# A change to a kernel

A Trainium2 kernel in Tile for eight cores. Each change is traced through the code before it is run; then its result is given, and at the end why.

## The inputs

From the reference program:

~~~python
kernel_name = 'mk_vit_tower_postln_d1_tok_img256_r4_00addf'
~~~

The reference program's inputs, by name, type and shape, before any split over the cores:

~~~text
x: bfloat16 [4, 64, 128, 64]
L0_tok_W: bfloat16 [64, 1152]
L0_attn_Wq: bfloat16 [64, 64]
L0_attn_bq: bfloat16 [64]
L0_attn_Wk: bfloat16 [64, 64]
L0_attn_bk: bfloat16 [64]
L0_attn_Wv: bfloat16 [64, 64]
L0_attn_bv: bfloat16 [64]
L0_attn_Wo: bfloat16 [64, 64]
L0_attn_bo: bfloat16 [64]
L0_ffn_sW1: bfloat16 [64, 64]
L0_ffn_sb1: bfloat16 [64]
L0_ffn_sW2: bfloat16 [64, 128]
L0_ffn_sb2: bfloat16 [128]
L0_ffn_sW3: bfloat16 [128, 64]
L0_ffn_sb3: bfloat16 [64]
L0_ffn_eW1: bfloat16 [4, 64, 128]
L0_ffn_eb1: bfloat16 [4, 128]
L0_ffn_eW2: bfloat16 [4, 128, 64]
L0_ffn_eb2: bfloat16 [4, 64]
L0_ffn_eW3: bfloat16 [4, 64, 64]
L0_ffn_eb3: bfloat16 [4, 64]
L0_ffn_gW: bfloat16 [64, 4]
L0_ffn_gb: bfloat16 [4]
~~~

## The kernel

This version passes the check below.

~~~python
import numpy as np
import ml_dtypes
import concourse.bass as bass
from concourse import mybir
F32 = mybir.dt.float32
BF = mybir.dt.bfloat16
I32 = mybir.dt.int32
AF = mybir.ActivationFunctionType
OP = mybir.AluOpType
AX = mybir.AxisListType
ET = mybir.EngineType
GROUPS = [list(range(8))]
SAFE = float((4 * 36) ** 2)
NC = 1184
def input_shard_spec():
    return {"x": (("core_a", "core_b"), None, None, "hbm")}
def _consts():
    c = np.zeros((128, NC), np.float32)
    c[:, 0:128] = np.eye(128)
    for q in range(2):
        r = slice(64 * q, 64 * q + 64)
        cen = np.eye(64) - 1.0 / 64
        c[r, 128 + 64 * q : 192 + 64 * q] = 1.0 / 64
        c[r, 256:320] = cen
        c[r, 320 + 64 * q : 384 + 64 * q] = cen
    f = np.arange(9)[:, None]
    l = np.arange(16)[None, :]
    ang = 2 * np.pi * f * l / 16
    d = np.concatenate([np.cos(ang), -np.sin(ang)], 0) / 4
    for g in range(2):
        c[32 * g : 32 * g + 18, 448:464] = d
    for h in range(4):
        for e in range(16):
            c[16 * h + e, 464 + 32 * h + e] = 1
            c[32 * h + e, 736 + h] = 1
        c[32 * h + 16 : 32 * h + 18, 740] = 1
        c[32 * h : 32 * h + 32, 741 + h % 2] = 1
    c[0:64, 592:656] = np.eye(64)
    c[0:64, 656:720] = np.eye(64)
    t = np.where(np.arange(4)[None, :] < np.arange(4)[:, None], -1e-37, 0.0)
    t[np.arange(4), np.arange(4)] = 3e38
    c[:, 720:736] = t.reshape(1, 16)
    return c.astype(ml_dtypes.bfloat16)
def kernel(tc, ins, outs):
    nc = tc.nc
    out = outs[0]
    x = ins["x"]
    g_ = lambda n: ins["L0_" + n][(slice(None),) * len(ins["L0_" + n].shape)]
    cdram = nc.inline_tensor(_consts(), name="vt_consts")
    with (
        tc.sbuf_pool(name="sb", bufs=1) as sb,
        tc.sbuf_pool(name="wk", bufs=2) as wk,
        tc.sbuf_pool(name="pt", bufs=3) as ptp,
        tc.psum_pool(name="psS", bufs=2) as psS,
        tc.psum_pool(name="psA", bufs=2) as psA,
        tc.psum_pool(name="psM", bufs=2) as psM,
        nc.allow_non_contiguous_dma(reason="small weight layouts"),
        nc.allow_low_precision(reason="bf16 operands"),
    ):
        mm = nc.tensor.matmul
        startup = tc.manual_schedule(engines={ET.PE, ET.Activation, ET.DVE})
        startup.__enter__()
        nc.scalar.preload_act_table_set("natural_log_exp_and_others")
        Wt = sb.tile([128, 32, 64], BF, name="Wt")
        wr = g_("tok_W").rearrange("(g o) (r c) -> g r o c", g=2, c=64)
        dft = sb.tile([128, 16], BF, name="dft")
        xt = sb.tile([128, 72, 32], BF, name="xt")
        cst = sb.tile([128, NC], BF, name="cst")
        wq = sb.tile([64, 3, 64], BF, name="wq")
        bcol = sb.tile([64, 4], BF, name="bcol")
        col = lambda nm: g_(nm).rearrange("(c u) -> c u", u=1)
        nc.sync.dma_start(out=Wt[0:18], in_=wr[0])
        nc.scalar.dma_start(out=Wt[32:50], in_=wr[1])
        nc.sync.dma_start(out=dft[:], in_=cdram[:, 448:464])
        nc.gpsimd.dma_start(out=cst[:, 464:743], in_=cdram[:, 464:743])
        for g in range(2):
            nc.sync.dma_start(out=xt[64 * g : 64 * g + 64, 0:64, :], in_=x[0, :, 64 * g : 64 * g + 64, :])
        nc.gpsimd.dma_start(out=bcol[:, 0:1], in_=col("attn_bq"))
        nc.gpsimd.dma_start(out=bcol[:, 1:2], in_=col("attn_bk"))
        for k, nm in enumerate(("attn_Wq", "attn_Wk", "attn_Wv")):
            nc.sync.dma_start(out=wq[:, k], in_=g_(nm)[:, :])
        bvb = sb.tile([128, 64], BF, name="bvb")
        nc.gpsimd.dma_start(out=bvb[:], in_=g_("attn_bv").partition_broadcast(128))
        nc.gpsimd.dma_start(out=bcol[:, 2:3], in_=col("attn_bo"))
        nc.sync.dma_start(out=cst[:, 0:448], in_=cdram[:, 0:448])
        warm = sb.tile([128, 512], BF, name="warm")
        nc.vector.memset(warm[:], 0.0)
        ident = cst[:, 0:128]
        VAR = cst[:, 128:256]
        CEN = cst[:, 256:320]
        CENB = cst[:, 320:448]
        EH = cst[0:64, 464:592]
        E2 = cst[0:64, 592:720]
        EYE = cst[0:64, 592:656]
        TIE = cst[:, 720:736]
        SEL = cst[:, 736:740]
        eps = sb.tile([128, 1], F32, name="eps")
        nc.vector.memset(eps[:], 1e-5)
        ones1 = sb.tile([1, 128], BF, name="ones1")
        nc.vector.memset(ones1[:], 1.0)
        pid = nc.vector.partition_id()
        pair, other = pid // 2, (pid + 1) % 2
        wo = sb.tile([64, 4, 32], BF, name="wo")
        nc.gpsimd.memset(wo[:], 0.0)
        V = [sb.tile([128, 2, 2, 4, 32], BF, name=f"V{s}") for s in range(2)]
        for s in range(2):
            nc.gpsimd.memset(V[s][:], 1.0)
        nc.sync.dma_start(out=wo[:, :, 0:16], in_=g_("attn_Wo").rearrange("o (h d) -> o h d", h=4))
        gW = sb.tile([128, 2, 2, 4], BF, name="gW")
        eW1 = sb.tile([128, 2, 4, 128], BF, name="eW1")
        sW1 = sb.tile([128, 2, 64], BF, name="sW1")
        sW2 = sb.tile([128, 2, 128], BF, name="sW2")
        W3 = sb.tile([128, 5, 64], BF, name="W3")
        gb = sb.tile([1, 2, 2, 4], BF, name="gb")
        b1r = sb.tile([4, 128], BF, name="b1r")
        b2r = sb.tile([2, 128], BF, name="b2r")
        sb2r = sb.tile([1, 128], BF, name="sb2r")
        b3 = sb.tile([1, 6, 64], BF, name="b3")
        eW2 = sb.tile([128, 4, 64], BF, name="eW2")
        for t in (W3, gW, eW1, sW1, sW2):
            nc.gpsimd.memset(t[:], 0.0)
        lo, hi = slice(0, 64), slice(64, 128)
        for e in range(2):
            nc.sync.dma_start(
                out=W3[64 * e : 64 * e + 64, e:4:2, :], in_=g_("ffn_eW3").rearrange("(p e) h o -> e h p o", p=2)[e]
            )
        nc.sync.dma_start(out=W3[:, 4, :], in_=g_("ffn_sW3")[:, :])
        nc.sync.dma_start(out=b3[:, 0:4, :], in_=g_("ffn_eb3").rearrange("(u e) o -> u e o", u=1))
        nc.sync.dma_start(out=b3[:, 4, :], in_=g_("ffn_sb3").rearrange("(u e) -> u e", u=1))
        nc.sync.dma_start(out=gW[lo, 0, 0, :], in_=g_("ffn_gW")[:, :])
        nc.sync.dma_start(out=gb[:, 0, 0, :], in_=g_("ffn_gb").rearrange("(u e) -> u e", u=1))
        nc.sync.dma_start(out=eW1[lo, 0], in_=g_("ffn_eW1").rearrange("e f h -> f e h"))
        nc.sync.dma_start(out=sW1[lo, 0, :], in_=g_("ffn_sW1")[:, :])
        nc.sync.dma_start(out=bcol[:, 3:4], in_=col("ffn_sb1"))
        nc.sync.dma_start(out=b1r[:], in_=g_("ffn_eb1"))
        nc.sync.dma_start(out=b2r[:], in_=g_("ffn_eb2").rearrange("(p e) h -> p (e h)", p=2))
        nc.sync.dma_start(out=sb2r[:], in_=g_("ffn_sb2").rearrange("(u e) -> u e", u=1))
        nc.sync.dma_start(out=eW2[:], in_=g_("ffn_eW2").rearrange("e h g -> h e g"))
        nc.sync.dma_start(out=sW2[lo, 0, :], in_=g_("ffn_sW2")[:, :])
        nc.gpsimd.tensor_copy(b3[:, 5], b3[:, 4])
        nc.gpsimd.tensor_copy(gW[hi, 0, 1], gW[lo, 0, 0])
        nc.gpsimd.tensor_scalar(gW[:, 1], gW[:, 0], -1.0, None, OP.mult)
        nc.gpsimd.tensor_copy(gb[:, 0, 1], gb[:, 0, 0])
        nc.gpsimd.tensor_scalar(gb[:, 1], gb[:, 0], -1.0, None, OP.mult)
        nc.gpsimd.tensor_copy(eW1[hi, 1], eW1[lo, 0])
        nc.gpsimd.tensor_copy(sW1[hi, 1], sW1[lo, 0])
        nc.gpsimd.tensor_copy(sW2[hi, 1], sW2[lo, 0])
        pwarm = psS.tile([128, 2, 512], F32, name="S")
        for _ in range(6):
            mm(pwarm[:, 0], lhsT=warm[:, 0:128], rhs=warm[:], start=True, stop=True)
        Weff = sb.tile([128, 16, 64], BF, name="Weff")
        pw = [psM.tile([128, 512], F32, name="m") for g in range(2)]
        for oo in range(32):
            for d in range(2):
                for g in range(2):
                    mm(
                        pw[g][64 * d : 64 * d + 64, oo * 16 : oo * 16 + 16],
                        lhsT=Wt[32 * g : 32 * g + 18, oo, :],
                        rhs=dft[32 * g : 32 * g + 18, :],
                        start=True,
                        stop=True,
                    )
        wv_out = Weff[:].rearrange("p l (g o) -> p g o l", g=2)
        nc.vector.tensor_copy(wv_out[:, 0], pw[0][:].rearrange("p (o l) -> p o l", l=16))
        nc.scalar.copy(wv_out[:, 1], pw[1][:].rearrange("p (o l) -> p o l", l=16))
        nc.vector.tensor_copy(xt[0:64, 64:72, :], xt[64:128, 0:8, :])
        nc.vector.tensor_copy(xt[64:128, 64:72, :], xt[64:128, 63:64, :].to_broadcast([64, 8, 32]))
        for _ in range(2):
            mm(pwarm[:, 0], lhsT=warm[:, 0:128], rhs=warm[:], start=True, stop=True)
        pT = psS.tile([128, 2, 512], F32, name="S")
        for q in range(2):
            r = slice(64 * q, 64 * q + 64)
            mm(pT[r, 0, 0:128], lhsT=wq[:, 0], rhs=EH, start=True, stop=True)
            mm(pT[r, 0, 128:256], lhsT=wq[:, 1], rhs=EH, start=True, stop=True)
        WT = sb.tile([128, 256], BF, name="WT")
        nc.scalar.copy(WT[:], pT[:, 0, 0:256])
        WvoT = sb.tile([128, 128], BF, name="WvoT")
        bqk = sb.tile([128, 7], F32, name="bqk")
        WqT, WkT, WvT, WoT = WT[:, 0:128], WT[:, 128:256], WvoT[:, 0:64], WvoT[:, 64:128]
        ph = [psA.tile([128, 512], F32, name="acc") for g in range(2)]
        for l in range(16):
            for q in range(2):
                for g in range(2):
                    t0 = l + 8 * q
                    mm(
                        ph[g][64 * q : 64 * q + 64, 0:128],
                        lhsT=Weff[64 * g : 64 * g + 64, l, :],
                        rhs=xt[64 * g : 64 * g + 64, t0 : t0 + 49 : 16, :],
                        start=l == 0,
                        stop=l == 15,
                    )
        hc = sb.tile([128, 32, 2, 4], BF, name="hc")
        hr = sb.tile([128, 32, 2, 4], BF, name="hr")
        for g in range(2):
            src = ph[g][:, 0:128].rearrange("p (m v) -> p m v", m=4)
            nc.vector.tensor_scalar(hc[:, :, g].rearrange("p v m -> p m v"), src, 1e4, -1e4, OP.min, OP.max)
        hcf = hc[:].rearrange("p v g m -> p (v g m)")
        hrf = hr[:].rearrange("p v g m -> p (v g m)")
        mm(pT[:, 0, 384:385], lhsT=EH, rhs=bcol[:, 0:1], start=True, stop=True)
        mm(pT[:, 0, 385:386], lhsT=EH, rhs=bcol[:, 1:2], start=True, stop=True)
        nc.vector.tensor_copy(bqk[:, 0:2], pT[:, 0, 384:386])
        nc.vector.tensor_copy(bqk[:, 5:7], cst[:, 741:743])
        nc.vector.tensor_tensor(bqk[:, 3:5], bqk[:, 5:7], bqk[:, 0:1].to_broadcast([128, 2]), OP.mult)
        nc.vector.tensor_tensor(bqk[:, 1:2], bqk[:, 1:2], cst[:, 740:741], OP.add)
        hall = sb.tile([128, 8, 256], BF, name="hall")
        with tc.collective(replica_groups=GROUPS, shared_outs=[hall[:]], sems=1) as cc:
            (recv,) = cc.sems
            inc = cc.remote_dma_broadcast_einops(hall[:], hcf, remote_sem=recv, repeat="R p f -> S p R f")
            cc.wait_inc(recv, inc, acquire=[hall[:]])
        QT = sb.tile([128, 2, 2, 2, 128], BF, name="QT")
        KT = [sb.tile([128, 2, 2, 128], BF, name=f"KT{s}") for s in range(2)]
        def project(w, h, tile_view):
            for q in range(2):
                mm(tile_view(q), lhsT=w[64 * q : 64 * q + 64, :], rhs=h[64 * q : 64 * q + 64, :], start=True, stop=True)
        pq = psS.tile([128, 2, 512], F32, name="S")
        pk = [psM.tile([128, 256], F32, name="m") for q in range(2)]
        project(WqT, hcf, lambda q: pq[:, q, 0:256])
        project(WkT, hcf, lambda q: pk[q][:])
        def evac_q(eng, b, i):
            c = slice(128 * b, 128 * b + 128)
            if eng is nc.scalar:
                nc.scalar.activation(
                    QT[:, i, b], pq[:, :, c], AF.Identity, bias=bqk[:, 3 + i : 4 + i], scale=bqk[:, 5 + i : 6 + i]
                )
            else:
                nc.vector.tensor_scalar(
                    QT[:, i, b], pq[:, :, c], bqk[:, 5 + i : 6 + i], bqk[:, 3 + i : 4 + i], OP.mult, OP.add
                )
        def evac_k(s, q, src):
            nc.vector.tensor_scalar(
                KT[s][:, :, q, :], src.rearrange("p (b t) -> p b t", b=2), bqk[:, 1:2], None, OP.add
            )
        evac_q(nc.scalar, 0, 0)
        evac_q(nc.scalar, 0, 1)
        evac_k(0, 0, pk[0][:])
        for i in range(2):
            evac_q(nc.vector, 1, i)
        evac_k(0, 1, pk[1][:])
        for q in range(2):
            mm(pT[64 * q : 64 * q + 64, 0, 256:320], lhsT=wq[:, 2], rhs=EYE, start=True, stop=True)
        nc.vector.tensor_copy(WvT, pT[:, 0, 256:320])
        def project_v(s, h):
            pv = [psM.tile([128, 2, 64], F32, name="m") for q in range(2)]
            for b in range(2):
                for q in range(2):
                    r = slice(64 * q, 64 * q + 64)
                    mm(pv[q][:, b], lhsT=h[r, b * 128 : b * 128 + 128], rhs=WvT[r, :], start=True, stop=True)
            for q in range(2):
                nc.vector.tensor_tensor(
                    V[s][:, q, :, :, 0:16],
                    pv[q][:].rearrange("p b (h d) -> p b h d", h=4),
                    bvb[:].rearrange("p (h d) -> p h d", h=4).unsqueeze(1).to_broadcast([128, 2, 4, 16]),
                    OP.add,
                )
        def scores(S, b, s, q, kb, i):
            for j in range(2):
                r = slice(64 * j, 64 * j + 64)
                mm(
                    S[:, j, i * 256 : i * 256 + 256],
                    lhsT=KT[s][r, kb, q, :],
                    rhs=QT[r, i, b].rearrange("p q t -> p (q t)"),
                    start=True,
                    stop=True,
                )
        def av(acc, P, s, q, kb, heads, first, last):
            for h in heads:
                mm(
                    acc[32 * h : 32 * h + 32, 0:256],
                    lhsT=V[s][:, q, kb, h, :],
                    rhs=P[:, h // 2, (h % 2) * 256 : (h % 2) * 256 + 256],
                    start=first,
                    stop=last,
                )
        TILES = [(s, q, kb) for s in range(2) for q in range(2) for kb in range(2)]
        def new_s(b, t):
            S = psS.tile([128, 2, 512], F32, name="S")
            scores(S, b, *TILES[t], 0)
            return S
        def do_exp(S):
            P = ptp.tile([128, 2, 512], BF, name="P")
            nc.scalar.activation(P[:], S[:], AF.Exp, scale=0.25)
            return P
        SHUF = [16 + (i % 16) for i in range(32)]
        flat = out.rearrange("b t o -> (b t o)").rearrange("(r b p f) -> b p r f", r=8, b=2, p=128)
        def tail(b, A):
            last = b == 1
            den = wk.tile([128, 256], F32, name="den")
            nc.vector.stream_shuffle(den[:], A[:, 0:256], SHUF)
            rec = wk.tile([128, 256], F32, name="rec")
            if last:
                nc.scalar.activation(rec[:], den[:], AF.Ln)
                nc.scalar.activation(rec[:], rec[:], AF.Exp, scale=-1.0)
            else:
                nc.vector.reciprocal(rec[:], den[:])
            yield 0
            aT = wk.tile([128, 256], BF, name="aT")
            nc.vector.tensor_tensor(aT[:], A[:, 0:256], rec[:], OP.mult)
            for q in range(2):
                r = slice(64 * q, 64 * q + 64)
                mm(A[r, 256:384], lhsT=WoT, rhs=aT[:, q * 128 : q * 128 + 128], start=True, stop=False)
                mm(A[r, 256:384], lhsT=CEN[r, :], rhs=hrf[r, b * 128 : b * 128 + 128], start=False, stop=True)
            zs = wk.tile([128, 128], BF, name="zs")
            nc.vector.tensor_copy(zs[:], A[:, 256:384])
            sq = wk.tile([128, 128], BF, name="sq")
            nc.vector.tensor_tensor(sq[:], zs[:], zs[:], OP.mult)
            yield 1
            mm(A[:, 384:512], lhsT=VAR, rhs=sq[:], start=True, stop=True)
            lnv = wk.tile([128, 128], F32, name="lnv")
            nc.scalar.activation(lnv[:], A[:, 384:512], AF.Ln, bias=eps[:])
            rstd = wk.tile([128, 128], BF, name="rstd")
            nc.scalar.activation(rstd[:], lnv[:], AF.Exp, scale=-0.5)
            yT = wk.tile([128, 128], BF, name="yT")
            nc.vector.tensor_tensor(yT[:], zs[:], rstd[:], OP.mult)
            yield 2
            lg = A[:, 0:16]
            mm(lg, lhsT=yT[:], rhs=gW[:].rearrange("p s q e -> p (s q e)"), start=True, stop=False)
            mm(lg, lhsT=ones1[:], rhs=gb[:].rearrange("p s q e -> p (s q e)"), start=False, stop=True)
            mm(A[:, 128:256], lhsT=sW1[:].rearrange("p q h -> p (q h)"), rhs=yT[:], start=True, stop=True)
            h1 = [wk.tile([128, 2, 256], BF, name=f"h1{p}") for p in range(2)]
            m1v = []
            for p in range(2):
                if last:
                    m1 = psS.tile([128, 2, 512], F32, name="S")
                    m1v += [m1[:, e, 0:256] for e in range(2)]
                else:
                    m1 = psM.tile([128, 2, 256], F32, name="m")
                    m1v += [m1[:, e] for e in range(2)]
                for e in range(2):
                    for q in range(2):
                        mm(
                            m1v[2 * p + e][:, 128 * q : 128 * q + 128],
                            lhsT=eW1[:, q, 2 * p + e, :],
                            rhs=yT[:],
                            start=True,
                            stop=True,
                        )
            def evac1(k):
                dst = h1[k // 2][:, k % 2]
                if last and k < 2:
                    nc.scalar.activation(dst, m1v[k], AF.Relu, bias=b12[:, k : k + 1])
                else:
                    nc.vector.tensor_scalar(dst, m1v[k], b12[:, k : k + 1], 0.0, OP.add, OP.max)
            sh1 = wk.tile([128, 128], BF, name="sh1")
            lgs = wk.tile([128, 2, 4], F32, name="lgs")
            nc.vector.tensor_copy(lgs[:], A[:, 0:8].rearrange("p (q e) -> p q e", q=2))
            nmx = wk.tile([128, 2], F32, name="nmx")
            nc.vector.tensor_reduce(nmx[:], A[:, 8:16].rearrange("p (q e) -> p q e", q=2), AX.X, OP.min)
            nc.vector.tensor_scalar(sh1[:], A[:, 128:256], b12[:, 7:8], 0.0, OP.add, OP.max)
            bc = lambda t: t[:].unsqueeze(2).to_broadcast([128, 2, 4])
            t1 = wk.tile([128, 2, 4], F32, name="t1")
            nc.vector.tensor_tensor(t1[:], lgs[:], bc(nmx), OP.add)
            dl = wk.tile([128, 2, 4, 4], F32, name="dl")
            nc.vector.tensor_tensor(
                dl[:],
                lgs[:].unsqueeze(2).to_broadcast([128, 2, 4, 4]),
                lgs[:].unsqueeze(3).to_broadcast([128, 2, 4, 4]),
                OP.subtract,
            )
            evac1(0)
            ex = wk.tile([128, 2, 4], F32, name="ex")
            nc.scalar.activation(ex[:], t1[:], AF.Exp)
            evac1(1)
            bt = wk.tile([128, 2, 16], F32, name="bt")
            nc.vector.tensor_tensor(
                bt[:],
                dl[:].rearrange("p q a b -> p q (a b)"),
                TIE.unsqueeze(1).to_broadcast([128, 2, 16]),
                OP.is_gt,
            )
            evac1(2)
            rk = wk.tile([128, 2, 4], F32, name="rk")
            nc.vector.tensor_reduce(rk[:], bt[:].rearrange("p q (a b) -> p q a b", a=4), AX.X, OP.add)
            sm = wk.tile([128, 2], F32, name="sm")
            nc.vector.tensor_reduce(sm[:], ex[:], AX.X, OP.add)
            yield 3
            evac1(3)
            rs = wk.tile([128, 2], F32, name="rs")
            nc.vector.reciprocal(rs[:], sm[:])
            h2 = [wk.tile([128, 256], BF, name=f"h2{p}") for p in range(2)]
            m2 = []
            for p in range(2):
                m2.append(psM.tile([128, 256], F32, name="m"))
                for e in range(2):
                    mm(m2[p][64 * e : 64 * e + 64], lhsT=eW2[:, 2 * p + e, :], rhs=h1[p][:, e], start=True, stop=True)
            if last:
                ms = psS.tile([128, 2, 512], F32, name="S")[:, 0, 0:256]
            else:
                ms = A[:, 0:256]
            for q in range(2):
                mm(ms[:, 128 * q : 128 * q + 128], lhsT=sW2[:, q, :], rhs=sh1[:], start=True, stop=True)
            t2 = wk.tile([128, 2, 4], F32, name="t2")
            if last:
                nc.scalar.activation(h2[0][:], m2[0][:], AF.Relu, bias=b12[:, 4:5])
            else:
                nc.vector.tensor_scalar(h2[0][:], m2[0][:], b12[:, 4:5], 0.0, OP.add, OP.max)
            nc.vector.scalar_tensor_tensor(t2[:], ex[:], -1.0, bc(rs), OP.add, OP.mult)
            eu = wk.tile([128, 2, 4], F32, name="eu")
            nc.scalar.activation(eu[:], t2[:], AF.Exp)
            nc.vector.tensor_scalar(h2[1][:], m2[1][:], b12[:, 5:6], 0.0, OP.add, OP.max)
            us = wk.tile([128, 2, 4], F32, name="us")
            nc.vector.scalar_tensor_tensor(us[:], rk[:], 2.0, eu[:], OP.is_lt, OP.mult)
            sh2 = wk.tile([128, 256], BF, name="sh2")
            s2 = wk.tile([128, 2], F32, name="s2")
            r2 = wk.tile([128, 2], F32, name="r2")
            wg = wk.tile([128, 2, 4], F32, name="wg")
            if last:
                nc.scalar.activation(sh2[:], ms, AF.Relu, bias=b12[:, 6:7])
                nc.vector.tensor_reduce(s2[:], us[:], AX.X, OP.add)
            else:
                nc.vector.tensor_reduce(s2[:], us[:], AX.X, OP.add)
                nc.vector.tensor_scalar(sh2[:], ms, b12[:, 6:7], 0.0, OP.add, OP.max)
            nc.vector.reciprocal(r2[:], s2[:])
            nc.vector.tensor_tensor(wg[:], us[:], bc(r2), OP.mult)
            yield 4
            prod = [wk.tile([128, 4, 64], BF, name=f"prod{q}") for q in range(2)]
            for q in range(2):
                m3 = psM.tile([128, 4, 64], F32, name="m")
                t = slice(q * 128, q * 128 + 128)
                mm(
                    m3[:].rearrange("p e f -> p (e f)"),
                    lhsT=ones1[:],
                    rhs=b3c[:, 0:4].rearrange("p e f -> p (e f)"),
                    start=True,
                    stop=False,
                )
                for p in range(2):
                    mm(
                        m3[:, 2 * p : 2 * p + 2].rearrange("p e f -> p (e f)"),
                        lhsT=h2[p][:, t],
                        rhs=W3c[:, 2 * p : 2 * p + 2].rearrange("p e f -> p (e f)"),
                        start=False,
                        stop=p == 1,
                    )
                if last and q == 0:
                    for e in range(4):
                        nc.scalar.activation(prod[q][:, e], m3[:, e], AF.Copy, scale=wg[:, q, e : e + 1])
                else:
                    nc.vector.tensor_tensor(
                        prod[q][:], m3[:], wg[:, q].unsqueeze(2).to_broadcast([128, 4, 64]), OP.mult
                    )
            z2 = A[:, 256:384]
            mm(z2, lhsT=yT[:], rhs=CENB, start=True, stop=False)
            mm(z2, lhsT=ones1[:], rhs=b3c[:, 4:6].rearrange("p e f -> p (e f)"), start=False, stop=False)
            z2q = [A[:, 256 + 64 * q : 320 + 64 * q] for q in range(2)]
            for q in range(2):
                mm(z2q[q], lhsT=sh2[:, q * 128 : q * 128 + 128], rhs=W3c[:, 4], start=False, stop=False)
            yield 5
            for q in range(2):
                for e in range(4):
                    mm(z2q[q], lhsT=ident, rhs=prod[q][:, e], start=False, stop=q == 1 and e == 3)
            mine = wk.tile([128, 2, 64], BF, name="mine")
            ss = wk.tile([128, 2], F32, name="ss")
            zc = wk.tile([128, 2, 64], F32, name="zc")
            junk = wk.tile([128, 64], F32, name="junk")
            nc.vector.tensor_copy(zc[:].rearrange("p q f -> p (q f)"), z2)
            for q in range(2):
                nc.vector.scalar_tensor_tensor(
                    junk[:], zc[:, q], 1.0, zc[:, q], OP.mult, OP.mult, accum_out=ss[:, q : q + 1]
                )
            yield 6
            l2 = wk.tile([128, 2], F32, name="l2")
            nc.scalar.activation(l2[:], ss[:], AF.Ln, bias=eps[:], scale=1.0 / 64)
            rd = wk.tile([128, 2], F32, name="rd")
            nc.scalar.activation(rd[:], l2[:], AF.Exp, scale=-0.5)
            for q in range(2):
                eng = nc.vector if last else nc.gpsimd
                eng.tensor_scalar(mine[:, q], zc[:, q], rd[:, q : q + 1], None, OP.mult)
            every = wk.tile([128, 8, 128], BF, name="every")
            with tc.collective(replica_groups=GROUPS, shared_outs=[every[:]], sems=1) as cc:
                (recv,) = cc.sems
                inc = cc.remote_dma_broadcast_einops(
                    every[:], mine[:].rearrange("p q f -> p (q f)"), remote_sem=recv, repeat="R p f -> S p R f"
                )
                cc.wait_inc(recv, inc, acquire=[every[:]])
            nc.sync.dma_start(out=flat[b], in_=every[:])
        acc = [None, None]
        hooks = {}
        queue = [(b, t) for b in range(2) for t in range(8)]
        S = {}
        P = {}
        def new_tile(n):
            S[n] = new_s(*queue[n])
            scores(S[n], queue[n][0], *TILES[queue[n][1]], 1)
        def run(pre):
            new_tile(0)
            new_tile(1)
            startup.__exit__(None, None, None)
            pre()
            for n in range(16):
                b, t = queue[n]
                P[n] = do_exp(S[n])
                if acc[b] is None:
                    acc[b] = psA.tile([128, 512], F32, name="acc")
                if n + 2 < 16:
                    new_tile(n + 2)
                av(acc[b], P[n], *TILES[t], range(4), t == 0, t == 7)
                for f in hooks.get(n, ()):
                    f()
        hp = sb.tile([128, 256], BF, name="hp")
        def partner_k():
            nc.vector.tensor_copy(
                hp[:],
                hall[:]
                .rearrange("p (b s) f -> p b s f", s=2)[:, bass.ds(pair, 1), bass.ds(other, 1), :]
                .rearrange("p a b f -> p (a b f)"),
            )
            pk1 = [psM.tile([128, 256], F32, name="m") for q in range(2)]
            project(WkT, hp[:], lambda q: pk1[q][:])
            for q in range(2):
                evac_k(1, q, pk1[q][:])
        sqs = [sb.tile([128, 4, 128], BF, name=f"sqs{k}") for k in range(4)]
        flag = sb.tile([1, 1], I32, name="flag")
        def squares(k, src):
            v = src.rearrange("p b q t -> p (b q) t")
            nc.vector.tensor_tensor(sqs[k][:], v, v, OP.mult)
        nrm = sb.tile([128, 2, 4], BF, name="nrm")
        mxr = sb.tile([8, 1], BF, name="mxr")
        mxs = sb.tile([1, 8], F32, name="mxs")
        pn = []
        def check1():
            pn.append(psM.tile([128, 512], F32, name="m"))
            for blk in range(4):
                for i in range(2):
                    mm(pn[0][:, 4 * blk : 4 * blk + 4], lhsT=sqs[i][:, blk], rhs=SEL, start=i == 0, stop=i == 1)
            for k in range(2):
                for blk in range(4):
                    c = 16 + 4 * (4 * k + blk)
                    mm(pn[0][:, c : c + 4], lhsT=sqs[2 + k][:, blk], rhs=SEL, start=True, stop=True)
            nc.vector.tensor_reduce(nrm[:, 0], pn[0][:, 0:16].rearrange("p (t h) -> p h t", h=4), AX.X, OP.max)
            nc.vector.tensor_reduce(nrm[:, 1], pn[0][:, 16:48].rearrange("p (t h) -> p h t", h=4), AX.X, OP.max)
        def check2():
            mm(pn[0][0:8, 64:192], lhsT=nrm[:].rearrange("p a h -> p (a h)"), rhs=ident, start=True, stop=True)
            nc.vector.tensor_reduce(mxr[:], pn[0][0:8, 64:192], AX.X, OP.max)
        def check3():
            mm(pn[0][0:1, 192:200], lhsT=mxr[:], rhs=ident[0:8, 0:8], start=True, stop=True)
            nc.vector.tensor_copy(mxs[:], pn[0][0:1, 192:200])
            pr = sb.tile([1, 4], F32, name="pr")
            nc.vector.tensor_tensor(pr[:], mxs[:, 0:4], mxs[:, 4:8], OP.mult)
            pr2 = sb.tile([1, 4], F32, name="pr2")
            nc.vector.tensor_scalar(pr2[:], pr[:], SAFE, None, OP.is_le)
            nc.vector.tensor_reduce(flag[:], pr2[:], AX.X, OP.min)
        b12 = sb.tile([128, 8], F32, name="b12")
        W3c = sb.tile([128, 5, 64], BF, name="W3c")
        b3c = sb.tile([1, 6, 64], BF, name="b3c")
        def ffn_prep():
            pb = psM.tile([128, 8], F32, name="m")
            mm(pb[:, 0:4], lhsT=b1r[:], rhs=ident[0:4, 0:4], start=True, stop=True)
            mm(pb[:, 4:6], lhsT=b2r[:], rhs=ident[0:2, 0:2], start=True, stop=True)
            mm(pb[:, 6:7], lhsT=sb2r[:], rhs=ones1[:, 0:1], start=True, stop=True)
            mm(pb[:, 7:8], lhsT=E2, rhs=bcol[:, 3:4], start=True, stop=True)
            nc.vector.tensor_copy(b12[:], pb[:])
            for t, tc_, n, p in ((W3, W3c, 5, 128), (b3, b3c, 6, 1)):
                mean = sb.tile([p, n], F32, name=f"mean{n}")
                nc.vector.tensor_reduce(mean[:], t[:], AX.X, OP.add)
                nc.vector.scalar_tensor_tensor(
                    tc_[:], mean[:].unsqueeze(2).to_broadcast([p, n, 64]), -1.0 / 64, t[:], OP.mult, OP.add
                )
        def fallback():
            for b in range(2):
                for q2 in range(2):
                    mxp = wk.tile([128, 4, 2, 2], F32, name="fmx")
                    for s in range(2):
                        for h in range(4):
                            f = psM.tile([128, 512], F32, name="m")
                            r = slice(64 * (h // 2), 64 * (h // 2) + 64)
                            mm(
                                f[:],
                                lhsT=QT[r, h % 2, b, q2, :],
                                rhs=KT[s][r].rearrange("p b q t -> p (b q t)"),
                                start=True,
                                stop=True,
                            )
                            nc.vector.tensor_reduce(mxp[:, h, s], f[:].rearrange("p (b c) -> p b c", b=2), AX.X, OP.max)
                    mx = wk.tile([128, 4], F32, name="fm")
                    nc.vector.tensor_reduce(mx[:], mxp[:].rearrange("p h s u -> p h (s u)"), AX.X, OP.max)
                    hi = wk.tile([128, 4, 32], BF, name="fhi")
                    nc.vector.memset(hi[:], 0.0)
                    nc.vector.tensor_scalar(hi[:, :, 16], mx[:], -1.0, None, OP.mult)
                    nc.vector.scalar_tensor_tensor(hi[:, :, 17], mx[:], -1.0, hi[:, :, 16], OP.mult, OP.subtract)
                    f = psM.tile([128, 128], F32, name="m")
                    mm(f[:], lhsT=hi[:].rearrange("p h e -> p (h e)"), rhs=ident, start=True, stop=True)
                    for i in range(2):
                        nc.vector.scalar_tensor_tensor(
                            QT[:, i, b, q2], f[:], bqk[:, 5 + i : 6 + i], QT[:, i, b, q2], OP.mult, OP.add
                        )
            for t, (s, q, kb) in enumerate(TILES):
                p = ptp.tile([128, 2, 512], BF, name="P")
                for i in range(2):
                    for j in range(2):
                        f = psM.tile([128, 256], F32, name="m")
                        r = slice(64 * j, 64 * j + 64)
                        mm(f[:], lhsT=KT[s][r, kb, q, :], rhs=QT[r, i, 0].rearrange("p q t -> p (q t)"), start=True, stop=True)
                        nc.scalar.activation(p[:, j, i * 256 : i * 256 + 256], f[:], AF.Exp, scale=0.25)
                av(acc[0], p, s, q, kb, range(4), t == 0, t == 7)
            for n in (8, 9):
                for i in range(2):
                    scores(S[n], queue[n][0], *TILES[queue[n][1]], i)
        def first():
            project_v(0, hcf)
            po = psM.tile([128, 65], F32, name="m")
            mm(po[:, 0:64], lhsT=wo[:].rearrange("p a b -> p (a b)"), rhs=CEN[0:64, :], start=True, stop=True)
            mm(po[:, 64:65], lhsT=E2, rhs=bcol[:, 2:3], start=True, stop=True)
            nc.vector.tensor_copy(WoT, po[:, 0:64])
            nc.vector.tensor_copy(bqk[:, 2:3], po[:, 64:65])
            for g in range(2):
                src = ph[g][:, 0:128].rearrange("p (m v) -> p m v", m=4)
                nc.vector.tensor_scalar(hr[:, :, g].rearrange("p v m -> p m v"), src, bqk[:, 2:3], None, OP.add)
        ok = []
        def load_flag():
            ok.append(nc.values_load(flag[:], engines=[ET.PE, ET.Activation, ET.DVE], min_val=0, max_val=1))
        def guard():
            with tc.If(ok[0] < 1):
                fallback()
        tA = []
        def step():
            if not tA:
                tA.append(tail(0, acc[0]))
            next(tA[0], None)
        hooks[0] = [partner_k]
        hooks[2] = [
            lambda: project_v(1, hp[:]),
            lambda: [squares(k, v) for k, v in enumerate((QT[:, 0], QT[:, 1], KT[0][:], KT[1][:]))],
        ]
        hooks[3] = [check1]
        hooks[4] = [check2]
        hooks[5] = [check3]
        hooks[6] = [load_flag, ffn_prep]
        hooks[7] = [guard] + [step] * 8
        run(first)
        tB = tail(1, acc[1])
        next(tB)
        step()
        for _ in range(2):
            next(tB, None)
            step()
        for _ in range(10):
            step()
            next(tB, None)
~~~

## The check

Each version is built for the chip and then run in the instruction-level simulator with its race detector on. The run must end, and the outputs must be finite and agree with the reference within bounds. A version can fail by a data race, a semaphore race, a deadlock, NaN or inf, wrong values, a read of memory that it has not written, or a refusal by the build. The simulator fills memory that was never written with NaN and refuses most reads of bytes that still belong to an earlier tile. Tile gives a tile its slot at its first write; tiles of one tag take their slots in the order in which the code first writes them, while other ready work may be reordered; a deadlock over slots is found when the kernel is built.

## Change 1, to the kernel above

~~~diff
--- before.py
+++ after.py
@@ -146,7 +146,7 @@
         nc.gpsimd.tensor_copy(sW1[hi, 1], sW1[lo, 0])
         nc.gpsimd.tensor_copy(sW2[hi, 1], sW2[lo, 0])
         pwarm = psS.tile([128, 2, 512], F32, name="S")
-        for _ in range(6):
+        for _ in range(9):
             mm(pwarm[:, 0], lhsT=warm[:, 0:128], rhs=warm[:], start=True, stop=True)
         Weff = sb.tile([128, 16, 64], BF, name="Weff")
         pw = [psM.tile([128, 512], F32, name="m") for g in range(2)]
@@ -165,8 +165,6 @@
         nc.scalar.copy(wv_out[:, 1], pw[1][:].rearrange("p (o l) -> p o l", l=16))
         nc.vector.tensor_copy(xt[0:64, 64:72, :], xt[64:128, 0:8, :])
         nc.vector.tensor_copy(xt[64:128, 64:72, :], xt[64:128, 63:64, :].to_broadcast([64, 8, 32]))
-        for _ in range(2):
-            mm(pwarm[:, 0], lhsT=warm[:, 0:128], rhs=warm[:], start=True, stop=True)
         pT = psS.tile([128, 2, 512], F32, name="S")
         for q in range(2):
             r = slice(64 * q, 64 * q + 64)
@@ -231,14 +229,10 @@
                 KT[s][:, :, q, :], src.rearrange("p (b t) -> p b t", b=2), bqk[:, 1:2], None, OP.add
             )
         evac_q(nc.scalar, 0, 0)
-        evac_q(nc.scalar, 0, 1)
         evac_k(0, 0, pk[0][:])
-        for i in range(2):
-            evac_q(nc.vector, 1, i)
-        evac_k(0, 1, pk[1][:])
+        evac_q(nc.vector, 0, 1)
         for q in range(2):
             mm(pT[64 * q : 64 * q + 64, 0, 256:320], lhsT=wq[:, 2], rhs=EYE, start=True, stop=True)
-        nc.vector.tensor_copy(WvT, pT[:, 0, 256:320])
         def project_v(s, h):
             pv = [psM.tile([128, 2, 64], F32, name="m") for q in range(2)]
             for b in range(2):
@@ -274,27 +268,31 @@
         TILES = [(s, q, kb) for s in range(2) for q in range(2) for kb in range(2)]
         def new_s(b, t):
             S = psS.tile([128, 2, 512], F32, name="S")
+            if t >= 2 or b:
+                mm(S[:, 0, 0:256], lhsT=warm[:, 0:128], rhs=warm[:, 0:256], start=True, stop=True)
             scores(S, b, *TILES[t], 0)
             return S
-        def do_exp(S):
+        def do_exp(S, halves=False):
             P = ptp.tile([128, 2, 512], BF, name="P")
-            nc.scalar.activation(P[:], S[:], AF.Exp, scale=0.25)
+            for c in (slice(0, 256), slice(256, 512)) if halves else (slice(0, 512),):
+                nc.scalar.activation(P[:, :, c], S[:, :, c], AF.Exp, scale=0.25)
             return P
-        SHUF = [16 + (i % 16) for i in range(32)]
+        U = [sb.tile([128, 8, 32], BF, name=f"U{b}") for b in range(2)]
+        for b in range(2):
+            nc.gpsimd.memset(U[b][:], 0.0)
         flat = out.rearrange("b t o -> (b t o)").rearrange("(r b p f) -> b p r f", r=8, b=2, p=128)
         def tail(b, A):
             last = b == 1
-            den = wk.tile([128, 256], F32, name="den")
-            nc.vector.stream_shuffle(den[:], A[:, 0:256], SHUF)
-            rec = wk.tile([128, 256], F32, name="rec")
-            if last:
-                nc.scalar.activation(rec[:], den[:], AF.Ln)
-                nc.scalar.activation(rec[:], rec[:], AF.Exp, scale=-1.0)
-            else:
-                nc.vector.reciprocal(rec[:], den[:])
+            T = wk.tile([128, 8, 32], F32, name="T")
+            nc.vector.transpose(T[:].rearrange("p k r -> p (k r)"), A[:, 0:256])
+            rec = wk.tile([128, 8], F32, name="rec")
+            nc.vector.reciprocal(rec[:], T[:, :, 16])
+            nc.vector.tensor_tensor(
+                U[b][:, :, 0:16], T[:, :, 0:16], rec[:].unsqueeze(2).to_broadcast([128, 8, 16]), OP.mult
+            )
+            aT = wk.tile([128, 256], BF, name="aT")
+            nc.vector.transpose(aT[:], U[b][:].rearrange("p k r -> p (k r)"))
             yield 0
-            aT = wk.tile([128, 256], BF, name="aT")
-            nc.vector.tensor_tensor(aT[:], A[:, 0:256], rec[:], OP.mult)
             for q in range(2):
                 r = slice(64 * q, 64 * q + 64)
                 mm(A[r, 256:384], lhsT=WoT, rhs=aT[:, q * 128 : q * 128 + 128], start=True, stop=False)
@@ -475,6 +473,7 @@
             nc.sync.dma_start(out=flat[b], in_=every[:])
         acc = [None, None]
         hooks = {}
+        mid = {}
         queue = [(b, t) for b in range(2) for t in range(8)]
         S = {}
         P = {}
@@ -483,16 +482,19 @@
             scores(S[n], queue[n][0], *TILES[queue[n][1]], 1)
         def run(pre):
             new_tile(0)
+            for i in range(2):
+                evac_q(nc.vector, 1, i)
             new_tile(1)
-            startup.__exit__(None, None, None)
             pre()
             for n in range(16):
                 b, t = queue[n]
-                P[n] = do_exp(S[n])
+                P[n] = do_exp(S[n], n == 0)
                 if acc[b] is None:
                     acc[b] = psA.tile([128, 512], F32, name="acc")
                 if n + 2 < 16:
                     new_tile(n + 2)
+                for f in mid.get(n, ()):
+                    f()
                 av(acc[b], P[n], *TILES[t], range(4), t == 0, t == 7)
                 for f in hooks.get(n, ()):
                     f()
@@ -535,10 +537,9 @@
             mm(pn[0][0:1, 192:200], lhsT=mxr[:], rhs=ident[0:8, 0:8], start=True, stop=True)
             nc.vector.tensor_copy(mxs[:], pn[0][0:1, 192:200])
             pr = sb.tile([1, 4], F32, name="pr")
-            nc.vector.tensor_tensor(pr[:], mxs[:, 0:4], mxs[:, 4:8], OP.mult)
-            pr2 = sb.tile([1, 4], F32, name="pr2")
-            nc.vector.tensor_scalar(pr2[:], pr[:], SAFE, None, OP.is_le)
-            nc.vector.tensor_reduce(flag[:], pr2[:], AX.X, OP.min)
+            prm = sb.tile([1, 1], F32, name="prm")
+            nc.vector.tensor_tensor_reduce(pr[:], mxs[:, 0:4], mxs[:, 4:8], 1.0, 0.0, OP.mult, OP.max, prm[:])
+            nc.vector.tensor_scalar(flag[:], prm[:], SAFE, None, OP.is_le)
         b12 = sb.tile([128, 8], F32, name="b12")
         W3c = sb.tile([128, 5, 64], BF, name="W3c")
         b3c = sb.tile([1, 6, 64], BF, name="b3c")
@@ -583,25 +584,29 @@
                         nc.vector.scalar_tensor_tensor(
                             QT[:, i, b, q2], f[:], bqk[:, 5 + i : 6 + i], QT[:, i, b, q2], OP.mult, OP.add
                         )
-            for t, (s, q, kb) in enumerate(TILES):
-                p = ptp.tile([128, 2, 512], BF, name="P")
+            for t, (s, q, kb) in enumerate(TILES[:7]):
+                p = wk.tile([128, 2, 512], BF, name="fP") if t < 6 else P[6]
                 for i in range(2):
                     for j in range(2):
                         f = psM.tile([128, 256], F32, name="m")
                         r = slice(64 * j, 64 * j + 64)
                         mm(f[:], lhsT=KT[s][r, kb, q, :], rhs=QT[r, i, 0].rearrange("p q t -> p (q t)"), start=True, stop=True)
                         nc.scalar.activation(p[:, j, i * 256 : i * 256 + 256], f[:], AF.Exp, scale=0.25)
-                av(acc[0], p, s, q, kb, range(4), t == 0, t == 7)
-            for n in (8, 9):
+                if t < 6:
+                    av(acc[0], p, s, q, kb, range(4), t == 0, False)
+            for n in (7, 8):
                 for i in range(2):
                     scores(S[n], queue[n][0], *TILES[queue[n][1]], i)
         def first():
+            nc.vector.tensor_copy(WvT, pT[:, 0, 256:320])
             project_v(0, hcf)
+            evac_k(0, 1, pk[1][:])
             po = psM.tile([128, 65], F32, name="m")
             mm(po[:, 0:64], lhsT=wo[:].rearrange("p a b -> p (a b)"), rhs=CEN[0:64, :], start=True, stop=True)
             mm(po[:, 64:65], lhsT=E2, rhs=bcol[:, 2:3], start=True, stop=True)
             nc.vector.tensor_copy(WoT, po[:, 0:64])
             nc.vector.tensor_copy(bqk[:, 2:3], po[:, 64:65])
+        def residual():
             for g in range(2):
                 src = ph[g][:, 0:128].rearrange("p (m v) -> p m v", m=4)
                 nc.vector.tensor_scalar(hr[:, :, g].rearrange("p v m -> p m v"), src, bqk[:, 2:3], None, OP.add)
@@ -616,23 +621,23 @@
             if not tA:
                 tA.append(tail(0, acc[0]))
             next(tA[0], None)
+        def attention_done():
+            startup.__exit__(None, None, None)
+            for _ in range(8):
+                step()
         hooks[0] = [partner_k]
+        hooks[1] = [lambda: project_v(1, hp[:])]
         hooks[2] = [
-            lambda: project_v(1, hp[:]),
             lambda: [squares(k, v) for k, v in enumerate((QT[:, 0], QT[:, 1], KT[0][:], KT[1][:]))],
+            residual,
         ]
         hooks[3] = [check1]
         hooks[4] = [check2]
-        hooks[5] = [check3]
-        hooks[6] = [load_flag, ffn_prep]
-        hooks[7] = [guard] + [step] * 8
+        mid[5] = [check3]
+        hooks[5] = [load_flag, ffn_prep]
+        mid[6] = [guard]
+        hooks[7] = [attention_done]
         run(first)
-        tB = tail(1, acc[1])
-        next(tB)
-        step()
-        for _ in range(2):
-            next(tB, None)
-            step()
-        for _ in range(10):
-            step()
-            next(tB, None)
+        with tc.high_priority():
+            for _ in tail(1, acc[1]):
+                pass
~~~

### Trace

1. The diff in order.
   - Warm-up: 6 matmuls become 9, and the two later ones go (`pwarm`, psS tag "S").
   - Evacuations: `evac_q(nc.scalar, 0, 1)` becomes a DVE call. `evac_q(nc.vector, 1, i)` moves into `run`. `evac_k(0, 1, pk[1][:])` and the `WvT` copy move into `first()`.
   - `new_s`: a dummy matmul into `S[:, 0, 0:256]`. `do_exp` can work in halves.
   - `tail`: shuffle and reciprocal become two 32x32 transposes, with new tiles `T`, `U0`, `U1` and a smaller `rec`.
   - `run`: a `mid` hook table, and `startup.__exit__` moves to hook 7.
   - `check3`: `tensor_tensor_reduce` into `prm`, then `flag`.
   - `fallback`: tiles 0..5 into `acc[0]`, `P[6]` redone, S[7] and S[8] redone; new wk tag "fP".
   - `first`/`residual` are split, the hooks are renumbered, and tail 1 runs under `high_priority`.

2. Warm-up. `warm` is memset before it is read, and `pwarm` is written only by PE. Dropping the last two matmuls ends `pwarm` earlier and removes no consumer's wait. Closed.

3. psS, tag "S", bufs=2. First writes run `pwarm`, `pT`, `pq`, S0, S1. `pwarm` takes slot 0, `pT` slot 1, `pq` slot 0 again. S0 needs slot 0, whose holder `pq` is last read by the two `evac_q(nc.vector, 1, i)` calls, now written after `new_tile(0)`. Does PE block DVE here? DVE's order is `evac_k(0,0)`, `evac_q(0,1)`, `evac_q(1,0)`, `evac_q(1,1)`. All read `pq`, `pk[0]` and `bqk`, which are produced before S0, so DVE runs on and frees slot 0. S1 needs slot 1, held by `pT` until `nc.vector.tensor_copy(WvT, pT[:, 0, 256:320])` in `first()`. That copy is DVE's next instruction, and its matmuls stand ahead of S0 on PE. It also proceeds, so these two late releases resolve.

4. QT reads. `scores` for b=0 reads `QT[r, i, 0]`: i=0 from the ACT evacuation, i=1 from the DVE one, both written before `new_tile(0)`. KT for tiles 0 and 1 is (s=0, q=0, kb=0/1), written by `evac_k(0, 0, ...)`. Tile 2 needs q=1, and `new_tile(2)` is traced after `first()`. No unwritten read here.

5. psM, tag "m", bufs=2. The pools use 2x2 banks for psS, 2 for psA and 2 for psM, so all 8 banks are taken and "m" has exactly two. First writes run `pw[0]`, `pw[1]`, `pk[0]`, `pk[1]`, then `pv[0]`, `pv[1]` of `project_v(0, hcf)`, then `po`. Before the change both `evac_k(0, 0, pk[0][:])` and `evac_k(0, 1, pk[1][:])` preceded `project_v`. Now `first()` reads:
   `nc.vector.tensor_copy(WvT, ...)`
   `project_v(0, hcf)`
   `evac_k(0, 1, pk[1][:])`
   Can `pv[1]` get its bank before the last read of `pk[1]`?

6. PE's order inside `project_v`, from `for b in range(2): for q in range(2)`:
   - b=0, q=0 writes `pv[0][:, 0]`. It takes the bank of `pk[0]`, freed by `evac_k(0,0)`.
   - b=0, q=1 writes `pv[1][:, 0]`. It needs the bank of `pk[1]`, whose reader `evac_k(0, 1, ...)` has not run.
   - b=1, q=0 writes `pv[0][:, 1]`.
   - b=1, q=1 writes `pv[1][:, 1]`.

   DVE's order: `WvT` copy; V add for q=0, reading all of `pv[q][:]` with q=0, so both b=0 and b=1; V add for q=1; then `evac_k(0, 1, pk[1][:])`.
   The V add for q=0 waits on PE's third matmul, the third stands behind the second, the second waits for the release of `pk[1]`, and that release waits for `evac_k(0,1)`, which stands behind the V add on DVE. The chain is a cycle.

7. Could reordering open the cycle? This code lies inside `startup = tc.manual_schedule(engines={ET.PE, ET.Activation, ET.DVE})`, entered at the top of the kernel. `startup.__exit__` formerly stood before `pre()`, so `first()` was freely scheduled; the change moves the exit to `attention_done` at hook 7. The name and engine set indicate that PE and DVE keep the written order over this span. Moving `evac_k(0,1)` ahead of the V add, or PE's third matmul ahead of the second, would break that order. Were PE's third matmul moved, the V add for q=0 could then finish and only the V add for q=1, which reads `pv[1]`, would stay ahead of `evac_k` on DVE. No other engine reads `pk[1]`. The cycle stands under written order.

8. Dummy matmul in `new_s`. It writes columns 0..255 of bank j=0, then `scores` with i=0, j=0 overwrites the same columns with `start=True`. The Trainium skill's PSUM page says a first matmul clears the bank's bits and overwrites, and that PSUM writes land in issue order. Nothing stale is added.

9. Guard at `mid[6]`. On reaching it, `P[6]` has been written from S[6], `new_tile(8)` has taken S[6]'s slot, and S[7] and S[8] are live. Fallback rebuilds tiles 0..5 with `start` at t=0, rewrites `P[6]`, and redoes `scores` for 7 and 8. `av` for 6 and 7 follows with `stop` at 7. Tile indices agree: queue[7] is (0,7) and queue[8] is (1,0).

10. Flag. `prm` is the maximum of four products and `flag` is `prm <= SAFE`; previously it was the minimum of four comparisons. Same value. `load_flag` follows at hook 5, after `mid[5]`.

11. Tail transposes. In partition group h, T[32h+r, k, e] = A[32h+e, 32k+r]. V's columns 16..31 are ones, so `T[:, :, 16]` is the denominator. `U` columns 16..31 stay at the memset zero, and the second 32x32 block transpose restores the layout. WoT's padding rows come from the zero-filled `wo`. Values agree, and the Trainium skill's VectorE page gives the 32x32 block form.

12. Residual. `hr` needs `bqk[:, 2:3]` from `first()` and is read by tail 0 after hook 7; `residual` runs at hook 2. `ph` shares psA with `acc`: `ph[0]`, `ph[1]` fill both slots, and `acc[0]` is first written by `av(0)` at n=0, while the last read of `ph` is now at hook 2. `av(0)` therefore waits for `residual`. On PE, `av(0)` stands before `partner_k`'s `project`, whose result DVE's `evac_k(1, ...)` needs, and on DVE that stands before `residual`. In written order this is a second cycle of the same kind, independent of step 6.

13. Weighing. Two slot cycles, over "m" and over "acc", both inside the extended manual schedule and met on every run; the first lies in `first()`. Data, indices and values elsewhere hold up. The forecast is a deadlock over slots, found while the kernel is built; the remaining doubt is whether the manual schedule fixes the order as strictly as its use suggests.

Verdict before the run: it deadlocks (chance of passing: 6 in 100).

### Result

The version deadlocked.

~~~text
concourse.bass_interp.DeadlockException: Deadlock detected!
Tile m_471 (needed by I-473, InstMatmult from kernel.py::241) is waiting for a slot of tag 'm' (without tag= or offset=, a tile's tag is its name) of pool 'psM' (bufs=2); all of that tag's slots are held by m_431, m_470.
If the tiles on a line above must be live at the same time, raise bufs= for their tag or give some of them another tag.
Core 0, ins I-474, InstMatmult from kernel.py::241 deadlocked waiting for instruction I-473, InstMatmult from kernel.py::241 to start in instruction I-474
Core 0, ins I-475, InstMatmult from kernel.py::241 deadlocked waiting for instruction I-473, InstMatmult from kernel.py::241 to start in instruction I-475
Core 0, ins I-476, InstTensorTensor from kernel.py::243 deadlocked waiting for instruction I-474, InstMatmult from kernel.py::241 to complete in instruction I-476
Core 0, ins I-477, InstTensorTensor from kernel.py::243 deadlocked waiting for instruction I-473, InstMatmult from kernel.py::241 to complete in instruction I-477
Core 0, ins I-477, InstTensorTensor from kernel.py::243 deadlocked waiting for instruction I-476, InstTensorTensor from kernel.py::243 to start in instruction I-477
Core 0, ins I-478, InstTensorScalarPtr from kernel.py::228 deadlocked waiting for instruction I-477, InstTensorTensor from kernel.py::243 to start in instruction I-478
Core 0, ins I-480, InstMatmult from kernel.py::605 deadlocked waiting for instruction I-473, InstMatmult from kernel.py::241 to start in instruction I-480
Core 0, ins I-480, InstMatmult from kernel.py::605 deadlocked waiting for instruction I-475, InstMatmult fro
~~~

## Trying a fix

Step 6: m_471 is `pv[1]`, held off by m_431 (`pk[1]`) and m_470 (`pv[0]`); I-478, line 228, is the late `evac_k`. Step 12 gives the same slip for `ph`, hidden so far. Both last reads must precede the waiting matmuls' dependants; `mid[0]` keeps `residual` separate.

~~~diff
--- before.py
+++ after.py
@@ -600,6 +600,6 @@
         def first():
             nc.vector.tensor_copy(WvT, pT[:, 0, 256:320])
+            evac_k(0, 1, pk[1][:])
             project_v(0, hcf)
-            evac_k(0, 1, pk[1][:])
             po = psM.tile([128, 65], F32, name="m")
             mm(po[:, 0:64], lhsT=wo[:].rearrange("p a b -> p (a b)"), rhs=CEN[0:64, :], start=True, stop=True)
@@ -630,6 +630,6 @@
         hooks[2] = [
             lambda: [squares(k, v) for k, v in enumerate((QT[:, 0], QT[:, 1], KT[0][:], KT[1][:]))],
-            residual,
         ]
+        mid[0] = [residual]
         hooks[3] = [check1]
         hooks[4] = [check2]
~~~

`evac_k(0, 1, ...)` now needs only earlier matmuls, so `pk[1]` is released before DVE waits on `pv[0]`. `residual` needs `ph` and the `bqk` column from `first()`, so it finishes without `av(0)` and frees psA before `partner_k`. No tile is added. The remaining risk is a later fault in the longer manual schedule, such as the guard inside it; the later "m" and "S" rotations resolve when followed in written order. Chance of passing: 79 in 100.

The patched version passed the check.

The run confirms that the patched order builds and ends with right values; it was not run on a chip. The patch cures both faults for the check; no run tested the `mid[0]` hunk alone, so the "acc" cycle rests on the code. `residual` now runs before the first `av` instead of at hook 2, so its deferral on DVE is given up. Another place to mend is `first()`, where `residual` could follow the copy into `bqk[:, 2:3]`.

## Why change 1 failed

The rule that decides the case comes from the code and the message: a slot frees only after its holder's last reader, so under written order that reader may not stand, on its engine, behind anything that waits for the next tile in the slot, directly or through an instruction held in written order behind that tile's first write. For "acc" the same rule holds, with `residual` as the last reader of `ph`.

In the earlier kernel both `evac_k(0, ...)` calls preceded `project_v`, `hr` was computed in `first()`, and the exit of the manual schedule preceded `pre()`.

On a chip. The build stops while the instructions are being ordered, so no program exists and nothing reaches a chip.

The trace in hindsight. The forecast was right, and step 6 decided it.

Step 7 rested on a guess, that `manual_schedule` keeps written order; the "to start" waits bear it out, and with it they answer the doubt left in step 13.

Step 12's second cycle holds when recounted from the code. No run shows it, since the build stopped at the first cycle, and the patched version removes both at once.

To carry over. When a read of a pooled tile is moved later, or more code is put under a manual schedule, check for each tag that every last read of the old holder precedes, on its engine, whatever waits for the new tile that takes its slot, directly or through instructions queued behind that tile's first write on another engine.
